# A change to a kernel

A Trainium2 kernel in Tile. Each change is traced through the code before it is run; then its result is given, and at the end why.

## The inputs

From the reference program:

~~~python
kernel_name = 'mk_adaln_d2_jaxref_r8_508d01'
~~~

The reference program's inputs, by name, type and shape:

~~~text
L0_attn_x: float32 [32, 256, 128]
L0_attn_Wq: float32 [128, 128]
L0_attn_bq: float32 [128]
L0_attn_Wk: float32 [128, 128]
L0_attn_bk: float32 [128]
L0_attn_Wv: float32 [128, 128]
L0_attn_bv: float32 [128]
L0_attn_Wo: float32 [128, 128]
L0_attn_bo: float32 [128]
L0_attn_slopes: float32 [16]
L0_ffn_router_weight: float32 [128, 16]
L0_ffn_gate_up_proj: float32 [16, 128, 128]
L0_ffn_gate_up_proj_bias: float32 [16, 128]
L0_ffn_down_proj: float32 [16, 64, 128]
L0_ffn_down_proj_bias: float32 [16, 128]
L0_c: float32 [32, 128]
L0_wmod: float32 [128, 768]
L1_attn_W_query: float32 [16, 128, 8]
L1_attn_W_key: float32 [16, 128, 8]
L1_attn_W_val: float32 [16, 128, 8]
L1_attn_W_out: float32 [16, 8, 128]
L1_ffn_router_w: float32 [16, 128]
L1_ffn_Wg: float32 [16, 128, 64]
L1_ffn_Wu: float32 [16, 128, 64]
L1_ffn_Wd: float32 [16, 64, 128]
L1_ffn_Sg: float32 [128, 256]
L1_ffn_Su: float32 [128, 256]
L1_ffn_Sd: float32 [256, 128]
L1_ffn_shared_gate_w: float32 [128, 1]
L1_c: float32 [32, 128]
L1_wmod: float32 [128, 768]
~~~

## The kernel

This version passes the check below.

~~~python
import math
from contextlib import ExitStack
import concourse.bass as bass
import concourse.tile as tile
from concourse import mybir
from concourse.masks import make_identity
from concourse._compat import with_exitstack
F32 = mybir.dt.float32
U32 = mybir.dt.uint32
AF = mybir.ActivationFunctionType
ALU = mybir.AluOpType
AX = mybir.AxisListType
PSUM = bass.MemoryType.PSUM
B, S, D = 32, 256, 128
H, HD = 16, 8
E, FI, FS = 16, 64, 256
EPS = 1e-5
P = 128
CB = 2
CT = CB * S
NT = CT // P
NCHUNK = B // CB
NQ = S // P
G, J, R = 4, 4, 32
R_ROW, R_COL = HD, HD + 1
NPAIR = E // 2
ALPHA, LIMIT = 1.702, 7.0
V_BQ, V_BK, V_SQ, V_SK, V_KONE, V_QONE, V_BO, V_BG, V_BU, V_SG = 0, 4, 8, 12, 16, 17, 18, 19, 27, 35
NVEC = 36
@with_exitstack
def two_layers(
    ctx: ExitStack,
    tc: tile.TileContext,
    x: bass.AP,
    cT0: bass.AP,
    cT1: bass.AP,
    wmod0: bass.AP,
    wmod1: bass.AP,
    vecs: bass.AP,
    bv: bass.AP,
    sel: bass.AP,
    wq0: bass.AP,
    wk0: bass.AP,
    wv0: bass.AP,
    wo0: bass.AP,
    wr0: bass.AP,
    wg0: bass.AP,
    wu0: bass.AP,
    wd0: bass.AP,
    bd0: bass.AP,
    wq1: bass.AP,
    wk1: bass.AP,
    wv1: bass.AP,
    wo1: bass.AP,
    wr1: bass.AP,
    wg1: bass.AP,
    wu1: bass.AP,
    wd1: bass.AP,
    sg1: bass.AP,
    su1: bass.AP,
    sd1: bass.AP,
    out: bass.AP,
):
    nc = tc.nc
    scale = 1.0 / math.sqrt(HD)
    const = ctx.enter_context(tc.tile_pool(name="const", bufs=1))
    def loaded(name, src, shape, eng=None):
        t = const.tile(shape, F32, tag=name, name=name)
        (eng or nc.sync).dma_start(t, src)
        return t
    xs = []
    def load_x(c):
        t = const.tile([P, NT, D], F32, tag=f"x{c}", name=f"x{c}")
        nc.sync.dma_start(t, x[c * CB : (c + 1) * CB].rearrange("b (t p) f -> p (b t) f", p=P))
        xs.append(t)
    load_x(0)
    vec = loaded("vec", vecs, [P, NVEC], nc.scalar)
    wq = [loaded("wq0", wq0, [P, G * P])]
    wk = [loaded("wk0", wk0, [P, G * P])]
    wv = [loaded("wv0", wv0, [P, D])]
    bvb = const.tile([P, D], F32, tag="bvb", name="bvb")
    nc.sync.dma_start(bvb, bv.partition_broadcast(P))
    wo = [loaded("wo0", wo0, [P, D])]
    wr = [loaded("wr0", wr0, [P, E])]
    for c in range(1, NCHUNK):
        load_x(c)
    sel_sb = loaded("sel", sel, [E, NPAIR * P])
    wg = [loaded("wg0", wg0, [P, E * FI])]
    wu = [loaded("wu0", wu0, [P, E * FI])]
    wd = [loaded("wd0", wd0, [P, NPAIR * D])]
    bd = loaded("bd0", bd0, [E, D])
    wq.append(loaded("wq1", wq1, [P, G * P]))
    wk.append(loaded("wk1", wk1, [P, G * P]))
    wv.append(loaded("wv1", wv1, [P, D]))
    wo.append(loaded("wo1", wo1, [P, D]))
    wr.append(loaded("wr1", wr1, [P, E]))
    wg.append(loaded("wg1", wg1, [P, E * FI]))
    wu.append(loaded("wu1", wu1, [P, E * FI]))
    wd.append(loaded("wd1", wd1, [P, NPAIR * D]))
    sg = loaded("sg1", sg1, [P, FS])
    su = loaded("su1", su1, [P, FS])
    sd = loaded("sd1", sd1, [P, 2, D])
    ident = const.tile([P, P], F32, tag="ident", name="ident")
    make_identity(nc, ident)
    mhalf = const.tile([P, NT], F32, tag="mhalf", name="mhalf")
    nc.gpsimd.memset(mhalf, -0.5)
    pos = const.tile([P, S], F32, tag="pos", name="pos")
    nc.gpsimd.iota(pos, [[1, S]], base=0, channel_multiplier=0, allow_small_or_imprecise_dtypes=True)
    iota_e = const.tile([P, NT, E], F32, tag="iota_e", name="iota_e")
    nc.gpsimd.iota(iota_e, [[0, NT], [1, E]], base=0, channel_multiplier=0, allow_small_or_imprecise_dtypes=True)
    vaug = []
    for i in range(2):
        t = const.tile([P, NQ, H, R], F32, tag=f"vaug{i}", name=f"vaug{i}")
        nc.gpsimd.memset(t, 0.0)
        nc.gpsimd.memset(t[:, :, :, HD : HD + 1], 1.0)
        vaug.append(t)
    mpad = []
    for g in range(G):
        t = const.tile([P, NQ, J, R], F32, tag=f"mpad{g}", name=f"mpad{g}")
        nc.gpsimd.memset(t, 0.0)
        mpad.append(t)
    nslope = const.tile([P, G], F32, tag="nslope", name="nslope")
    nc.vector.tensor_scalar(nslope, vec[:, V_SQ : V_SQ + G], -1.0, None, ALU.mult)
    bqs = const.tile([P, G], F32, tag="bqs", name="bqs")
    nc.vector.tensor_scalar(
        bqs, vec[:, V_BQ : V_BQ + G], scale, vec[:, V_QONE : V_QONE + 1], ALU.mult, ALU.add
    )
    bks = const.tile([P, G], F32, tag="bks", name="bks")
    nc.vector.tensor_scalar(
        bks, vec[:, V_BK : V_BK + G], vec[:, V_KONE : V_KONE + 1], None, ALU.add
    )
    qadd = const.tile([P, G, S], F32, tag="qadd", name="qadd")
    kadd = const.tile([P, G, S], F32, tag="kadd", name="kadd")
    for g in range(G):
        nc.vector.tensor_scalar(
            qadd[:, g, :], pos, nslope[:, g : g + 1], bqs[:, g : g + 1], ALU.mult, ALU.add
        )
        nc.vector.tensor_scalar(
            kadd[:, g, :], pos, vec[:, V_SK + g : V_SK + g + 1], bks[:, g : g + 1], ALU.mult, ALU.add
        )
    sgw = const.tile([P, P], F32, tag="sgw", name="sgw")
    nc.vector.tensor_copy(sgw, vec[:, V_SG : V_SG + 1].to_broadcast([P, P]))
    mods = []
    with tc.tile_pool(name="mod", bufs=2) as mp, tc.tile_pool(name="modp", bufs=2, space=PSUM) as mpp:
        for l in range(2):
            ct = mp.tile([P, B], F32, tag="ct", name=f"ct{l}")
            nc.scalar.dma_start(ct, (cT0, cT1)[l])
            wm = mp.tile([P, 6 * D], F32, tag="wm", name=f"wm{l}")
            nc.scalar.dma_start(wm, (wmod0, wmod1)[l])
            sig = mp.tile([P, B], F32, tag="sig", name=f"sig{l}")
            nc.scalar.activation(sig, ct, AF.Sigmoid)
            act = mp.tile([P, B], F32, tag="silu", name=f"silu{l}")
            nc.vector.tensor_tensor(act, ct, sig, ALU.mult)
            ps = mpp.tile([P, 6, B], F32, tag="ps", name=f"modps{l}")
            for k in range(6):
                nc.tensor.matmul(
                    ps[:, k, :], wm[:, k * D : (k + 1) * D], act, start=True, stop=True
                )
            m = const.tile([P, 6, B], F32, tag=f"mod{l}", name=f"mod{l}")
            nc.vector.tensor_copy(m, ps)
            for k in (1, 4):
                nc.vector.tensor_scalar(m[:, k, :], m[:, k, :], 1.0, None, ALU.add)
            for k in (2, 5):
                sgn = mp.tile([P, B], F32, tag="sgn", name=f"sgn{l}_{k}")
                nc.vector.tensor_scalar(sgn, m[:, k, :], 0.0, 2.0, ALU.is_ge, ALU.mult)
                neg = mp.tile([P, B], F32, tag="neg", name=f"neg{l}_{k}")
                nc.vector.tensor_scalar(neg, m[:, k, :], -1.0, 0.25, ALU.mult, ALU.max)
                mag = mp.tile([P, B], F32, tag="mag", name=f"mag{l}_{k}")
                nc.vector.tensor_tensor(mag, m[:, k, :], neg, ALU.max)
                nc.vector.scalar_tensor_tensor(m[:, k, :], sgn, -1.0, mag, ALU.add, ALU.mult)
            mods.append(m)
    gabo = const.tile([P, B], F32, tag="gabo", name="gabo")
    nc.vector.tensor_scalar(gabo, mods[0][:, 2, :], vec[:, V_BO : V_BO + 1], None, ALU.mult)
    h2s = [const.tile([P, CT], F32, tag=f"h2_{c}", name=f"h2_{c}") for c in range(NCHUNK)]
    scs = [const.tile([P, NT, E], F32, tag=f"sc_{c}", name=f"sc_{c}") for c in range(NCHUNK)]
    def per_seq(t, i):
        return t[:, i * S : (i + 1) * S]
    def norm_mod(c, l, k, hT, pools, u):
        work, small, mm = pools
        st = small.tile([P, NT, 6], F32, tag="st", name=f"st{u}")
        mv = small.tile([P, NT, 2], F32, tag="mv", name=f"mv{u}")
        for t in range(NT):
            nc.vector.bn_stats(st[:, t, :], xs[c][:, t, :])
            nc.vector.bn_aggr(mv[:, t, :], st[:, t, :])
        ve = small.tile([P, NT], F32, tag="ve", name=f"ve{u}")
        nc.vector.tensor_scalar(ve, mv[:, :, 1], EPS, None, ALU.add)
        rstd = small.tile([P, NT], F32, tag="rstd", name=f"rstd{u}")
        nc.gpsimd.tensor_tensor(rstd, ve, mhalf, ALU.pow)
        xn = work.tile([P, NT, D], F32, tag="xn", name=f"xn{u}")
        ps = mm.tile([P, CT], F32, tag="mm", name=f"xnT{u}")
        for t in range(NT):
            nc.vector.tensor_scalar(
                xn[:, t, :], xs[c][:, t, :], mv[:, t, 0:1], rstd[:, t : t + 1], ALU.subtract, ALU.mult
            )
            nc.tensor.transpose(ps[:, t * P : (t + 1) * P], xn[:, t, :], ident)
        for i in range(CB):
            b = c * CB + i
            nc.scalar.activation(
                per_seq(hT, i),
                per_seq(ps, i),
                AF.Identity,
                bias=mods[l][:, k, b : b + 1],
                scale=mods[l][:, k + 1, b : b + 1],
            )
    def residual(c, l, k, yT, bias, pools, u):
        work, _, mm = pools
        y2 = work.tile([P, CT], F32, tag="xn", name=f"y2{u}")
        for i in range(CB):
            b = c * CB + i
            nc.scalar.activation(
                per_seq(y2, i),
                per_seq(yT, i),
                AF.Identity,
                bias=0.0 if bias is None else bias[:, b : b + 1],
                scale=mods[l][:, k, b : b + 1],
            )
        back = mm.tile([P, NT, P], F32, tag="mm", name=f"back{u}")
        for t in range(NT):
            nc.tensor.transpose(back[:, t, :], y2[:, t * P : (t + 1) * P], ident)
        nc.vector.tensor_tensor(xs[c], back, xs[c], ALU.add)
    def router(c, l, pools, u):
        _, small, mm = pools
        lp = mm.tile([P, NT, E], F32, tag="mm", name=f"lp{u}")
        for t in range(NT):
            nc.tensor.matmul(
                lp[:, t, :], h2s[c][:, t * P : (t + 1) * P], wr[l], start=True, stop=True
            )
        val = small.tile([P, NT, E], F32, tag="val", name=f"val{u}")
        if l == 0:
            nc.vector.tensor_copy(val, lp)
        else:
            lg = small.tile([P, NT, E], F32, tag="lg", name=f"lg{u}")
            nc.vector.tensor_copy(lg, lp)
            mx = small.tile([P, NT, 1], F32, tag="mx", name=f"mx{u}")
            nc.vector.tensor_reduce(mx[:, :, 0], lg, AX.X, ALU.max)
            nc.vector.tensor_tensor(lg, lg, mx.to_broadcast([P, NT, E]), ALU.subtract)
            ex = small.tile([P, NT, E], F32, tag="ex", name=f"ex{u}")
            nc.scalar.activation(ex, lg, AF.Exp)
            sm = small.tile([P, NT, 1], F32, tag="sm", name=f"sm{u}")
            nc.vector.tensor_reduce(sm[:, :, 0], ex, AX.X, ALU.add)
            nc.vector.reciprocal(sm, sm)
            nc.vector.tensor_tensor(val, ex, sm.to_broadcast([P, NT, E]), ALU.mult)
        m8 = small.tile([P, NT, 8], F32, tag="m8", name=f"m8{u}")
        i8 = small.tile([P, NT, 8], U32, tag="i8", name=f"i8{u}")
        for t in range(NT):
            nc.vector.max(m8[:, t, :], val[:, t, :])
            nc.vector.max_index(i8[:, t, :], m8[:, t, :], val[:, t, :])
        ix = small.tile([P, NT, 2], F32, tag="ix", name=f"ix{u}")
        nc.vector.tensor_copy(ix, i8[:, :, 0:2])
        w = small.tile([P, NT, 2], F32, tag="w", name=f"w{u}")
        rs = small.tile([P, NT, 1], F32, tag="rs", name=f"rs{u}")
        if l == 0:
            d = small.tile([P, NT, 2], F32, tag="d", name=f"d{u}")
            nc.vector.tensor_tensor(
                d, m8[:, :, 0:2], m8[:, :, 0:1].to_broadcast([P, NT, 2]), ALU.subtract
            )
            top = small.tile([P, NT, 2], F32, tag="top", name=f"top{u}")
            nc.scalar.activation(top, d, AF.Exp)
        else:
            top = m8
        nc.vector.tensor_tensor(rs, top[:, :, 0:1], top[:, :, 1:2], ALU.add)
        nc.vector.reciprocal(rs, rs)
        nc.vector.tensor_tensor(w, top[:, :, 0:2], rs.to_broadcast([P, NT, 2]), ALU.mult)
        oh = [small.tile([P, NT, E], F32, tag=f"oh{n}", name=f"oh{n}{u}") for n in range(2)]
        for n in range(2):
            nc.vector.tensor_tensor(
                oh[n], iota_e, ix[:, :, n : n + 1].to_broadcast([P, NT, E]), ALU.is_equal
            )
            nc.gpsimd.tensor_tensor(
                oh[n], oh[n], w[:, :, n : n + 1].to_broadcast([P, NT, E]), ALU.mult
            )
        nc.gpsimd.tensor_tensor(scs[c], oh[0], oh[1], ALU.add)
    def attention_phase(l):
        with (
            tc.tile_pool(name=f"aw{l}", bufs=2) as work,
            tc.tile_pool(name=f"as{l}", bufs=2) as small,
            tc.tile_pool(name=f"ae{l}", bufs=3) as expp,
            tc.tile_pool(name=f"psc{l}", bufs=2, space=PSUM) as psc,
            tc.tile_pool(name=f"ppv{l}", bufs=2, space=PSUM) as ppv,
            tc.tile_pool(name=f"pmm{l}", bufs=2, space=PSUM) as mm,
        ):
            pools = (work, small, mm)
            def start(c):
                u = f"_a{l}_{c}"
                hT = work.tile([P, CT], F32, tag="hT", name=f"hT{u}")
                norm_mod(c, l, 0, hT, pools, u)
                qa = work.tile([P, G, CT], F32, tag="qa", name=f"qa{u}")
                ka = work.tile([P, G, CT], F32, tag="ka", name=f"ka{u}")
                for g in range(G):
                    for wt, to, add in ((wq, qa, qadd), (wk, ka, kadd)):
                        ps = mm.tile([P, CT], F32, tag="mm", name=f"qk{u}")
                        nc.tensor.matmul(
                            ps, wt[l][:, g * P : (g + 1) * P], hT, start=True, stop=True
                        )
                        mul = scale if to is qa else 1.0
                        if l == 0:
                            nc.vector.scalar_tensor_tensor(
                                to[:, g, :].rearrange("p (i s) -> p i s", i=CB),
                                ps.rearrange("p (i s) -> p i s", i=CB),
                                mul,
                                add[:, g : g + 1, :].to_broadcast([P, CB, S]),
                                ALU.mult,
                                ALU.add,
                            )
                        elif to is qa:
                            nc.scalar.mul(to[:, g, :], ps, mul)
                        else:
                            nc.scalar.activation(
                                to[:, g, :], ps, AF.Identity, bias=vec[:, V_KONE : V_KONE + 1]
                            )
                vp = mm.tile([P, NT, D], F32, tag="mm", name=f"vp{u}")
                for t in range(NT):
                    nc.tensor.matmul(
                        vp[:, t, :], hT[:, t * P : (t + 1) * P], wv[l], start=True, stop=True
                    )
                for i in range(CB):
                    for n in range(NQ):
                        to = vaug[i][:, n, :, 0:HD]
                        of = vp[:, i * NQ + n, :].rearrange("p (h d) -> p h d", h=H)
                        if l == 0:
                            nc.vector.tensor_tensor(
                                to, of, bvb.rearrange("p (h d) -> p h d", h=H), ALU.add
                            )
                        else:
                            nc.vector.tensor_copy(to, of)
                return qa, ka
            def maxima(qa, ka, i, g, half, u):
                sc = psc.tile([P, 2, NQ * S], F32, tag="sc", name=f"s1{u}_{g}_{half}")
                for n in range(NQ):
                    for jj in range(2):
                        r = slice((2 * half + jj) * R, (2 * half + jj + 1) * R)
                        q0 = i * S + n * P
                        nc.tensor.matmul(
                            sc[:, jj, n * S : (n + 1) * S],
                            qa[r, g, q0 : q0 + P],
                            ka[r, g, i * S : (i + 1) * S],
                            start=True,
                            stop=True,
                        )
                to = mpad[g][:, :, 2 * half : 2 * half + 2, R_ROW].rearrange("p n j -> p j n")
                nc.vector.tensor_reduce(
                    to, sc.rearrange("p j (n s) -> p j n s", n=NQ), AX.X, ALU.max, negate=True
                )
            def shifted(qa, i, g, u):
                ps = mm.tile([P, CT], F32, tag="mm", name=f"mT{u}_{g}")
                for n in range(NQ):
                    nc.tensor.transpose(
                        ps[:, n * P : (n + 1) * P], mpad[g][:, n].rearrange("p j r -> p (j r)"), ident
                    )
                q2 = work.tile([P, S], F32, tag="q2", name=f"q2{u}_{g}")
                nc.vector.tensor_tensor(q2, ps[:, :S], qa[:, g, i * S : (i + 1) * S], ALU.add)
                return q2
            def weigh(q2, ka, i, g, half, pv, u):
                sc = psc.tile([P, 2, NQ * S], F32, tag="sc", name=f"s2{u}_{g}_{half}")
                for n in range(NQ):
                    for jj in range(2):
                        r = slice((2 * half + jj) * R, (2 * half + jj + 1) * R)
                        k0 = i * S + n * P
                        nc.tensor.matmul(
                            sc[:, jj, n * S : (n + 1) * S],
                            ka[r, g, k0 : k0 + P],
                            q2[r, :],
                            start=True,
                            stop=True,
                        )
                ex = expp.tile([P, 2, NQ * S], F32, tag="ex", name=f"ex{u}_{g}_{half}")
                nc.scalar.activation(ex, sc, AF.Exp)
                for n in range(NQ):
                    for jj in range(2):
                        j = 2 * half + jj
                        nc.tensor.matmul(
                            pv[j * R : (j + 1) * R, g % 2, :],
                            vaug[i][:, n, g * J + j, :],
                            ex[:, jj, n * S : (n + 1) * S],
                            start=(n == 0),
                            stop=(n == NQ - 1),
                        )
            def attend(qa, ka, i, ctxT, u):
                cu = work.tile([P, G, S], F32, tag="cu", name=f"cu{u}")
                for half in range(2):
                    maxima(qa, ka, i, 0, half, u)
                pv = None
                for g in range(G):
                    q2 = shifted(qa, i, g, u)
                    if g % 2 == 0:
                        pv = ppv.tile([P, 2, S], F32, tag="pv", name=f"pv{u}_{g}")
                    for half in range(2):
                        if g + 1 < G:
                            maxima(qa, ka, i, g + 1, half, u)
                        weigh(q2, ka, i, g, half, pv, u)
                    if g % 2 == 1:
                        nc.scalar.copy(cu[:, g - 1 : g + 1, :], pv)
                cx = work.tile([P, NQ, D], F32, tag="cx", name=f"cx{u}")
                for n in range(NQ):
                    tp = mm.tile([P, H, R], F32, tag="mm", name=f"tp{u}_{n}")
                    for g in range(G):
                        nc.tensor.transpose(
                            tp[:, g * J : (g + 1) * J, :].rearrange("p j r -> p (j r)"),
                            cu[:, g, n * P : (n + 1) * P],
                            ident,
                        )
                    rec = small.tile([P, H, 1], F32, tag="rec", name=f"rec{u}_{n}")
                    nc.vector.reciprocal(rec, tp[:, :, HD : HD + 1])
                    nc.vector.tensor_tensor(
                        cx[:, n, :].rearrange("p (h d) -> p h d", h=H),
                        tp[:, :, 0:HD],
                        rec.to_broadcast([P, H, HD]),
                        ALU.mult,
                    )
                ps = mm.tile([P, CT], F32, tag="mm", name=f"cT{u}")
                for n in range(NQ):
                    nc.tensor.transpose(ps[:, n * P : (n + 1) * P], cx[:, n, :], ident)
                nc.scalar.copy(per_seq(ctxT, i), ps[:, :S])
            for c in range(NCHUNK):
                qa, ka = start(c)
                u = f"_a{l}_{c}"
                ctxT = work.tile([P, CT], F32, tag="ctxT", name=f"ctxT{u}")
                for i in range(CB):
                    attend(qa, ka, i, ctxT, f"{u}_{i}")
                yT = mm.tile([P, CT], F32, tag="mm", name=f"yT{u}")
                nc.tensor.matmul(yT, wo[l], ctxT, start=True, stop=True)
                residual(c, l, 2, yT, gabo if l == 0 else None, pools, u)
                norm_mod(c, l, 3, h2s[c], pools, f"_b{l}_{c}")
                router(c, l, pools, u)
    def expert_phase(l):
        with (
            tc.tile_pool(name=f"fw{l}", bufs=2) as work,
            tc.tile_pool(name=f"fe{l}", bufs=3) as ew,
            tc.tile_pool(name=f"pgu{l}", bufs=2, space=PSUM) as pgu,
            tc.tile_pool(name=f"po{l}", bufs=1, space=PSUM) as po,
            tc.tile_pool(name=f"pfm{l}", bufs=1, space=PSUM) as mm,
        ):
            pools = (work, None, mm)
            def up(wt, p, c, tag, u):
                ps = pgu.tile([P, CT], F32, tag=tag, name=f"{tag}{u}")
                nc.tensor.matmul(ps, wt[:, p * P : (p + 1) * P], h2s[c], start=True, stop=True)
                return ps
            def weight(p, scT, u):
                ps = pgu.tile([P, CT], F32, tag="bc", name=f"bc{u}")
                nc.tensor.matmul(ps, sel_sb[:, p * P : (p + 1) * P], scT, start=True, stop=True)
                return ps
            def pair_clamped(c, p, scT, u):
                gp = up(wg[0], p, c, "g", u)
                upp = up(wu[0], p, c, "u", u)
                bc = weight(p, scT, u)
                g1 = ew.tile([P, CT], F32, tag="g1", name=f"g1{u}")
                nc.vector.tensor_scalar(
                    g1, gp, vec[:, V_BG + p : V_BG + p + 1], LIMIT, ALU.add, ALU.min
                )
                s = ew.tile([P, CT], F32, tag="s", name=f"s{u}")
                nc.scalar.activation(s, g1, AF.Sigmoid, scale=ALPHA)
                u1 = ew.tile([P, CT], F32, tag="u1", name=f"u1{u}")
                nc.scalar.activation(u1, upp, AF.Identity, bias=vec[:, V_BU + p : V_BU + p + 1])
                nc.gpsimd.tensor_scalar(u1, u1, LIMIT, -LIMIT, ALU.min, ALU.max)
                nc.gpsimd.tensor_tensor(s, g1, s, ALU.mult)
                a = ew.tile([P, CT], F32, tag="a", name=f"a{u}")
                nc.vector.scalar_tensor_tensor(a, u1, 1.0, s, ALU.add, ALU.mult)
                nc.vector.tensor_tensor(a, bc, a, ALU.mult)
                return a
            def gated(wgt, wut, c, p, u):
                gp = up(wgt, p, c, "g", u)
                upp = up(wut, p, c, "u", u)
                s = ew.tile([P, CT], F32, tag="s", name=f"s{u}")
                nc.scalar.activation(s, gp, AF.Sigmoid)
                a = ew.tile([P, CT], F32, tag="a", name=f"a{u}")
                nc.vector.tensor_tensor(a, gp, s, ALU.mult)
                nc.vector.tensor_tensor(a, upp, a, ALU.mult)
                return a
            def pair_gated(c, p, scT, u):
                bc = weight(p, scT, u)
                a = gated(wg[1], wu[1], c, p, u)
                nc.vector.tensor_tensor(a, bc, a, ALU.mult)
                return a
            for c in range(NCHUNK):
                u = f"_f{l}_{c}"
                sp = mm.tile([P, CT], F32, tag="mm", name=f"sp{u}")
                for t in range(NT):
                    nc.tensor.transpose(sp[:E, t * P : (t + 1) * P], scs[c][:, t, :], ident)
                scT = work.tile([E, CT], F32, tag="scT", name=f"scT{u}")
                nc.scalar.copy(scT, sp[:E, :])
                oT = po.tile([P, CT], F32, tag="oT", name=f"oT{u}")
                if l == 0:
                    nc.tensor.matmul(oT, bd, scT, start=True, stop=False)
                else:
                    zp = pgu.tile([P, CT], F32, tag="bc", name=f"zp{u}")
                    nc.tensor.matmul(zp, sgw, h2s[c], start=True, stop=True)
                    z = work.tile([P, CT], F32, tag="z", name=f"z{u}")
                    nc.scalar.activation(z, zp, AF.Sigmoid)
                    for n in range(FS // P):
                        a = gated(sg, su, c, n, f"{u}_s{n}")
                        nc.gpsimd.tensor_tensor(a, a, z, ALU.mult)
                        nc.tensor.matmul(oT, sd[:, n, :], a, start=(n == 0), stop=False)
                for p in range(NPAIR):
                    a = (pair_clamped if l == 0 else pair_gated)(c, p, scT, f"{u}_{p}")
                    nc.tensor.matmul(
                        oT, wd[l][:, p * D : (p + 1) * D], a, start=False, stop=(p == NPAIR - 1)
                    )
                residual(c, l, 5, oT, None, pools, u)
                if l == 1:
                    nc.sync.dma_start(
                        out[c * CB : (c + 1) * CB].rearrange("b (t p) f -> p (b t) f", p=P), xs[c]
                    )
    for l in range(2):
        attention_phase(l)
        expert_phase(l)
def _laid_out(d):
    import numpy as np
    f = {k: np.asarray(v) for k, v in d.items()}
    c = np.ascontiguousarray
    def heads(w):
        o = np.zeros((w.shape[0], G, J, R), np.float32)
        o[..., :HD] = w.reshape(w.shape[0], G, J, HD)
        return o.reshape(w.shape[0], G * P)
    def rows(v):
        return heads(v[None]).reshape(G, P).T
    def at(r, v):
        o = np.zeros((J, R, G), np.float32)
        o[:, r, :] = np.broadcast_to(v, (H,)).reshape(G, J).T
        return o.reshape(P, G)
    def down(w):
        return c(w.reshape(NPAIR, 2 * FI, D).transpose(1, 0, 2)).reshape(P, NPAIR * D)
    def wide(w):
        return c(w.transpose(1, 0, 2)).reshape(D, -1)
    vec = np.zeros((P, NVEC), np.float32)
    vec[:, V_BQ : V_BQ + G] = rows(f["L0_attn_bq"])
    vec[:, V_BK : V_BK + G] = rows(f["L0_attn_bk"])
    vec[:, V_SQ : V_SQ + G] = at(R_ROW, f["L0_attn_slopes"])
    vec[:, V_SK : V_SK + G] = at(R_COL, f["L0_attn_slopes"])
    vec[:, V_KONE] = at(R_ROW, np.float32(1))[:, 0]
    vec[:, V_QONE] = at(R_COL, np.float32(1))[:, 0]
    vec[:, V_BO] = f["L0_attn_bo"]
    gub = f["L0_ffn_gate_up_proj_bias"]
    vec[:, V_BG : V_BG + NPAIR] = gub[:, ::2].reshape(NPAIR, P).T
    vec[:, V_BU : V_BU + NPAIR] = gub[:, 1::2].reshape(NPAIR, P).T
    vec[:, V_SG] = f["L1_ffn_shared_gate_w"][:, 0]
    sel = np.zeros((NPAIR, 2, FI, E), np.float32)
    for p in range(NPAIR):
        for e in range(2):
            sel[p, e, :, 2 * p + e] = 1.0
    gu = f["L0_ffn_gate_up_proj"]
    return {
        "x": c(f["L0_attn_x"]),
        "cT0": c(f["L0_c"].T),
        "cT1": c(f["L1_c"].T),
        "wmod0": c(f["L0_wmod"]),
        "wmod1": c(f["L1_wmod"]),
        "vecs": vec,
        "bv": c(f["L0_attn_bv"]),
        "sel": c(sel.reshape(NPAIR * P, E).T),
        "wq0": heads(c(f["L0_attn_Wq"].T)),
        "wk0": heads(c(f["L0_attn_Wk"].T)),
        "wv0": c(f["L0_attn_Wv"].T),
        "wo0": c(f["L0_attn_Wo"].T),
        "wr0": c(f["L0_ffn_router_weight"]),
        "wg0": wide(gu[:, :, ::2]),
        "wu0": wide(gu[:, :, 1::2]),
        "wd0": down(f["L0_ffn_down_proj"]),
        "bd0": c(f["L0_ffn_down_proj_bias"]),
        "wq1": heads(wide(f["L1_attn_W_query"])),
        "wk1": heads(wide(f["L1_attn_W_key"])),
        "wv1": wide(f["L1_attn_W_val"]),
        "wo1": c(f["L1_attn_W_out"].reshape(H * HD, D)),
        "wr1": c(f["L1_ffn_router_w"].T),
        "wg1": wide(f["L1_ffn_Wg"]),
        "wu1": wide(f["L1_ffn_Wu"]),
        "wd1": down(f["L1_ffn_Wd"]),
        "sg1": c(f["L1_ffn_Sg"]),
        "su1": c(f["L1_ffn_Su"]),
        "sd1": c(f["L1_ffn_Sd"].reshape(2, P, D).transpose(1, 0, 2)),
    }
def kernel(**inputs):
    import concourse.bacc as _bacc
    import concourse.tile as _tile
    from concourse import mybir as _mybir
    from concourse.bass_utils import run_bass_kernel_spmd as _run
    nc = _bacc.Bacc("TRN2", target_bir_lowering=False, num_devices=1)
    arrays, args = {}, {}
    for name, a in _laid_out(inputs).items():
        arrays[f"in_{name}_dram"] = a
        args[name] = nc.dram_tensor(
            f"in_{name}_dram", a.shape, _mybir.dt.from_np(a.dtype), kind="ExternalInput"
        ).ap()
    args["out"] = nc.dram_tensor("out_0_dram", (B, S, D), F32, kind="ExternalOutput").ap()
    with _tile.TileContext(nc) as tc:
        two_layers(tc, **args)
    r = _run(nc, [arrays], core_ids=[0])
    return r.results[0]["out_0_dram"]
~~~

## The check

Each version is built for the chip and then run in the instruction-level simulator with its race detector on. The run must end, and the outputs must be finite and agree with the reference within bounds. A version can fail by a data race, a semaphore race, a deadlock, NaN or inf, wrong values, a read of memory that it has not written, or a refusal by the build. The simulator fills memory that was never written with NaN and refuses most reads of bytes that still belong to an earlier tile. Tile gives a tile its slot at its first write; tiles of one tag take their slots in the order in which the code first writes them, while other ready work may be reordered; a deadlock over slots is found when the kernel is built.

## Change 1, to the kernel above

~~~diff
--- before.py
+++ after.py
@@ -21,12 +21,13 @@
 NT = CT // P
 NCHUNK = B // CB
 NQ = S // P
-G, J, R = 4, 4, 32
-R_ROW, R_COL = HD, HD + 1
+SG, J, A, R = 2, 4, 2, 32
+R_ROW, R_COL = A * HD, A * HD + 2
 NPAIR = E // 2
 ALPHA, LIMIT = 1.702, 7.0
-V_BQ, V_BK, V_SQ, V_SK, V_KONE, V_QONE, V_BO, V_BG, V_BU, V_SG = 0, 4, 8, 12, 16, 17, 18, 19, 27, 35
-NVEC = 36
+V_BQ, V_BK, V_SK, V_KONES, V_KMASK, V_KONE, V_QONE, V_BO = 0, 2, 4, 6, 7, 9, 11, 12
+V_BG, V_BU, V_SG = 13, 21, 29
+NVEC = 30
 @with_exitstack
 def two_layers(
     ctx: ExitStack,
@@ -75,8 +76,8 @@
         xs.append(t)
     load_x(0)
     vec = loaded("vec", vecs, [P, NVEC], nc.scalar)
-    wq = [loaded("wq0", wq0, [P, G * P])]
-    wk = [loaded("wk0", wk0, [P, G * P])]
+    wq = [loaded("wq0", wq0, [P, SG * P])]
+    wk = [loaded("wk0", wk0, [P, SG * P])]
     wv = [loaded("wv0", wv0, [P, D])]
     bvb = const.tile([P, D], F32, tag="bvb", name="bvb")
     nc.sync.dma_start(bvb, bv.partition_broadcast(P))
@@ -89,8 +90,8 @@
     wu = [loaded("wu0", wu0, [P, E * FI])]
     wd = [loaded("wd0", wd0, [P, NPAIR * D])]
     bd = loaded("bd0", bd0, [E, D])
-    wq.append(loaded("wq1", wq1, [P, G * P]))
-    wk.append(loaded("wk1", wk1, [P, G * P]))
+    wq.append(loaded("wq1", wq1, [P, SG * P]))
+    wk.append(loaded("wk1", wk1, [P, SG * P]))
     wv.append(loaded("wv1", wv1, [P, D]))
     wo.append(loaded("wo1", wo1, [P, D]))
     wr.append(loaded("wr1", wr1, [P, E]))
@@ -110,31 +111,26 @@
     nc.gpsimd.iota(iota_e, [[0, NT], [1, E]], base=0, channel_multiplier=0, allow_small_or_imprecise_dtypes=True)
     vaug = []
     for i in range(2):
-        t = const.tile([P, NQ, H, R], F32, tag=f"vaug{i}", name=f"vaug{i}")
+        t = const.tile([P, NT, SG * J, A, R], F32, tag=f"vaug{i}", name=f"vaug{i}")
         nc.gpsimd.memset(t, 0.0)
-        nc.gpsimd.memset(t[:, :, :, HD : HD + 1], 1.0)
+        for a in range(A):
+            nc.gpsimd.memset(t[:, :, :, a, R_ROW + a : R_ROW + a + 1], 1.0)
         vaug.append(t)
     mpad = []
-    for g in range(G):
-        t = const.tile([P, NQ, J, R], F32, tag=f"mpad{g}", name=f"mpad{g}")
+    for i in range(2):
+        t = const.tile([P, NQ, J, R], F32, tag=f"mpad{i}", name=f"mpad{i}")
         nc.gpsimd.memset(t, 0.0)
         mpad.append(t)
-    nslope = const.tile([P, G], F32, tag="nslope", name="nslope")
-    nc.vector.tensor_scalar(nslope, vec[:, V_SQ : V_SQ + G], -1.0, None, ALU.mult)
-    bqs = const.tile([P, G], F32, tag="bqs", name="bqs")
+    bqs = const.tile([P, SG], F32, tag="bqs", name="bqs")
     nc.vector.tensor_scalar(
-        bqs, vec[:, V_BQ : V_BQ + G], scale, vec[:, V_QONE : V_QONE + 1], ALU.mult, ALU.add
+        bqs, vec[:, V_BQ : V_BQ + SG], scale, vec[:, V_QONE : V_QONE + 1], ALU.mult, ALU.add
     )
-    bks = const.tile([P, G], F32, tag="bks", name="bks")
+    bks = const.tile([P, SG], F32, tag="bks", name="bks")
     nc.vector.tensor_scalar(
-        bks, vec[:, V_BK : V_BK + G], vec[:, V_KONE : V_KONE + 1], None, ALU.add
+        bks, vec[:, V_BK : V_BK + SG], vec[:, V_KONES : V_KONES + 1], None, ALU.add
     )
-    qadd = const.tile([P, G, S], F32, tag="qadd", name="qadd")
-    kadd = const.tile([P, G, S], F32, tag="kadd", name="kadd")
-    for g in range(G):
-        nc.vector.tensor_scalar(
-            qadd[:, g, :], pos, nslope[:, g : g + 1], bqs[:, g : g + 1], ALU.mult, ALU.add
-        )
+    kadd = const.tile([P, SG, S], F32, tag="kadd", name="kadd")
+    for g in range(SG):
         nc.vector.tensor_scalar(
             kadd[:, g, :], pos, vec[:, V_SK + g : V_SK + g + 1], bks[:, g : g + 1], ALU.mult, ALU.add
         )
@@ -274,154 +270,241 @@
         with (
             tc.tile_pool(name=f"aw{l}", bufs=2) as work,
             tc.tile_pool(name=f"as{l}", bufs=2) as small,
-            tc.tile_pool(name=f"ae{l}", bufs=3) as expp,
-            tc.tile_pool(name=f"psc{l}", bufs=2, space=PSUM) as psc,
-            tc.tile_pool(name=f"ppv{l}", bufs=2, space=PSUM) as ppv,
-            tc.tile_pool(name=f"pmm{l}", bufs=2, space=PSUM) as mm,
+            tc.tile_pool(name=f"ae{l}", bufs=6) as expp,
+            tc.tile_pool(name=f"psc{l}", bufs=3, space=PSUM) as psc,
+            tc.tile_pool(name=f"ppv{l}", bufs=1, space=PSUM) as ppv,
+            tc.tile_pool(name=f"pmm{l}", bufs=1, space=PSUM) as mm,
+            tc.manual_schedule(engines={mybir.EngineType.PE}),
         ):
             pools = (work, small, mm)
-            def start(c):
+            qas, kas, q2s, exs, pvs, cus, ctxs = {}, {}, {}, {}, {}, {}, {}
+            def unit(t):
+                b, w = divmod(t, 4)
+                c, w2 = divmod(b, CB * SG)
+                return c, w2 // SG, w2 % SG, w // 2, w % 2
+            NU = NCHUNK * CB * SG * 4
+            def pre(c):
                 u = f"_a{l}_{c}"
                 hT = work.tile([P, CT], F32, tag="hT", name=f"hT{u}")
                 norm_mod(c, l, 0, hT, pools, u)
-                qa = work.tile([P, G, CT], F32, tag="qa", name=f"qa{u}")
-                ka = work.tile([P, G, CT], F32, tag="ka", name=f"ka{u}")
-                for g in range(G):
-                    for wt, to, add in ((wq, qa, qadd), (wk, ka, kadd)):
-                        ps = mm.tile([P, CT], F32, tag="mm", name=f"qk{u}")
-                        nc.tensor.matmul(
-                            ps, wt[l][:, g * P : (g + 1) * P], hT, start=True, stop=True
+                yield
+                qa = work.tile([P, SG, CT], F32, tag="qa", name=f"qa{u}")
+                ps = psc.tile([P, SG, CT], F32, tag="sc", name=f"qp{u}")
+                for g in range(SG):
+                    nc.tensor.matmul(
+                        ps[:, g, :], wq[l][:, g * P : (g + 1) * P], hT, start=True, stop=True
+                    )
+                if l == 0:
+                    for g in range(SG):
+                        nc.scalar.activation(
+                            qa[:, g, :], ps[:, g, :], AF.Identity, bias=bqs[:, g : g + 1], scale=scale
                         )
-                        mul = scale if to is qa else 1.0
-                        if l == 0:
-                            nc.vector.scalar_tensor_tensor(
-                                to[:, g, :].rearrange("p (i s) -> p i s", i=CB),
-                                ps.rearrange("p (i s) -> p i s", i=CB),
-                                mul,
-                                add[:, g : g + 1, :].to_broadcast([P, CB, S]),
-                                ALU.mult,
-                                ALU.add,
-                            )
-                        elif to is qa:
-                            nc.scalar.mul(to[:, g, :], ps, mul)
-                        else:
-                            nc.scalar.activation(
-                                to[:, g, :], ps, AF.Identity, bias=vec[:, V_KONE : V_KONE + 1]
-                            )
+                else:
+                    nc.scalar.mul(qa, ps, scale)
+                qas[c] = qa
+                yield
+                kr = work.tile([P, SG, CT], F32, tag="kr", name=f"kr{u}")
+                ka = work.tile([P, A, SG, CT], F32, tag="ka", name=f"ka{u}")
+                ps = psc.tile([P, SG, CT], F32, tag="sc", name=f"kp{u}")
+                for g in range(SG):
+                    nc.tensor.matmul(
+                        ps[:, g, :], wk[l][:, g * P : (g + 1) * P], hT, start=True, stop=True
+                    )
+                if l == 0:
+                    nc.vector.tensor_tensor(
+                        kr.rearrange("p g (i s) -> p g i s", i=CB),
+                        ps.rearrange("p g (i s) -> p g i s", i=CB),
+                        kadd.rearrange("p g (i s) -> p g i s", i=1).to_broadcast([P, SG, CB, S]),
+                        ALU.add,
+                    )
+                else:
+                    nc.scalar.copy(kr, ps)
+                for a in range(A):
+                    mask = vec[:, V_KMASK + a : V_KMASK + a + 1]
+                    if l == 0:
+                        nc.gpsimd.tensor_scalar(ka[:, a], kr, mask, None, ALU.mult)
+                    else:
+                        nc.gpsimd.tensor_scalar(
+                            ka[:, a], kr, mask, vec[:, V_KONE + a : V_KONE + a + 1], ALU.mult, ALU.add
+                        )
+                kas[c] = ka
+                yield
                 vp = mm.tile([P, NT, D], F32, tag="mm", name=f"vp{u}")
                 for t in range(NT):
                     nc.tensor.matmul(
                         vp[:, t, :], hT[:, t * P : (t + 1) * P], wv[l], start=True, stop=True
                     )
-                for i in range(CB):
-                    for n in range(NQ):
-                        to = vaug[i][:, n, :, 0:HD]
-                        of = vp[:, i * NQ + n, :].rearrange("p (h d) -> p h d", h=H)
-                        if l == 0:
-                            nc.vector.tensor_tensor(
-                                to, of, bvb.rearrange("p (h d) -> p h d", h=H), ALU.add
-                            )
-                        else:
-                            nc.vector.tensor_copy(to, of)
-                return qa, ka
-            def maxima(qa, ka, i, g, half, u):
-                sc = psc.tile([P, 2, NQ * S], F32, tag="sc", name=f"s1{u}_{g}_{half}")
+                for a in range(A):
+                    to = vaug[c % 2][:, :, :, a, a * HD : (a + 1) * HD]
+                    of = vp.rearrange("p t (g a d) -> p t g a d", a=A, d=HD)[:, :, :, a, :]
+                    if l == 0:
+                        nc.vector.tensor_tensor(
+                            to,
+                            of,
+                            bvb.rearrange("p (t g a d) -> p t g a d", t=1, a=A, d=HD)[
+                                :, :, :, a, :
+                            ].to_broadcast([P, NT, SG * J, HD]),
+                            ALU.add,
+                        )
+                    else:
+                        nc.scalar.copy(to, of)
+                yield
+            def maxima_parts(t):
+                c, i, s, a, half = unit(t)
+                sc = psc.tile([P, 2, NQ * S], F32, tag="sc", name=f"s1_{l}_{t}")
+                todo = []
                 for n in range(NQ):
                     for jj in range(2):
                         r = slice((2 * half + jj) * R, (2 * half + jj + 1) * R)
                         q0 = i * S + n * P
-                        nc.tensor.matmul(
-                            sc[:, jj, n * S : (n + 1) * S],
-                            qa[r, g, q0 : q0 + P],
-                            ka[r, g, i * S : (i + 1) * S],
-                            start=True,
-                            stop=True,
+                        todo.append(
+                            (
+                                sc[:, jj, n * S : (n + 1) * S],
+                                qas[c][r, s, q0 : q0 + P],
+                                kas[c][r, a, s, i * S : (i + 1) * S],
+                            )
                         )
-                to = mpad[g][:, :, 2 * half : 2 * half + 2, R_ROW].rearrange("p n j -> p j n")
-                nc.vector.tensor_reduce(
-                    to, sc.rearrange("p j (n s) -> p j n s", n=NQ), AX.X, ALU.max, negate=True
-                )
-            def shifted(qa, i, g, u):
-                ps = mm.tile([P, CT], F32, tag="mm", name=f"mT{u}_{g}")
+                def after():
+                    to = mpad[(t // 4) % 2][:, :, 2 * half : 2 * half + 2, R_ROW + a]
+                    nc.vector.tensor_reduce(
+                        to.rearrange("p n j -> p j n"),
+                        sc.rearrange("p j (n s) -> p j n s", n=NQ),
+                        AX.X,
+                        ALU.max,
+                        negate=True,
+                    )
+                return todo, after
+            def shifted(b):
+                c, i, s, _, _ = unit(4 * b)
+                ps = mm.tile([P, CT], F32, tag="mm", name=f"mT_{l}_{b}")
                 for n in range(NQ):
                     nc.tensor.transpose(
-                        ps[:, n * P : (n + 1) * P], mpad[g][:, n].rearrange("p j r -> p (j r)"), ident
-                    )
-                q2 = work.tile([P, S], F32, tag="q2", name=f"q2{u}_{g}")
-                nc.vector.tensor_tensor(q2, ps[:, :S], qa[:, g, i * S : (i + 1) * S], ALU.add)
-                return q2
-            def weigh(q2, ka, i, g, half, pv, u):
-                sc = psc.tile([P, 2, NQ * S], F32, tag="sc", name=f"s2{u}_{g}_{half}")
+                        ps[:, n * P : (n + 1) * P],
+                        mpad[b % 2][:, n].rearrange("p j r -> p (j r)"),
+                        ident,
+                    )
+                q2 = work.tile([P, S], F32, tag="q2", name=f"q2_{l}_{b}")
+                nc.vector.tensor_tensor(q2, ps[:, :S], qas[c][:, s, i * S : (i + 1) * S], ALU.add)
+                q2s[b] = q2
+            def weigh_parts(t):
+                c, i, s, a, half = unit(t)
+                half = 1 - half
+                sc = psc.tile([P, 2, NQ * S], F32, tag="sc", name=f"s2_{l}_{t}")
+                todo = []
                 for n in range(NQ):
                     for jj in range(2):
                         r = slice((2 * half + jj) * R, (2 * half + jj + 1) * R)
                         k0 = i * S + n * P
+                        todo.append(
+                            (
+                                sc[:, jj, n * S : (n + 1) * S],
+                                kas[c][r, a, s, k0 : k0 + P],
+                                q2s[t // 4][r, :],
+                            )
+                        )
+                def after():
+                    ex = expp.tile([P, 2, NQ * S], F32, tag="ex", name=f"ex_{l}_{t}")
+                    nc.scalar.activation(ex, sc, AF.Exp)
+                    exs[t] = ex
+                return todo, after
+            def values(t):
+                c, i, s, a, _ = unit(t)
+                if s == 0 and a == 0:
+                    pvs[c, i] = ppv.tile([P, SG, S], F32, tag="pv", name=f"pv_{l}_{c}_{i}")
+                for n in range(NQ):
+                    for j in range(J):
+                        ex = exs[t if j < 2 else t - 1]
                         nc.tensor.matmul(
-                            sc[:, jj, n * S : (n + 1) * S],
-                            ka[r, g, k0 : k0 + P],
-                            q2[r, :],
-                            start=True,
-                            stop=True,
+                            pvs[c, i][j * R : (j + 1) * R, s, :],
+                            vaug[c % 2][:, i * NQ + n, s * J + j, a, :],
+                            ex[:, j % 2, n * S : (n + 1) * S],
+                            start=(a == 0 and n == 0),
+                            stop=(a == 1 and n == NQ - 1),
                         )
-                ex = expp.tile([P, 2, NQ * S], F32, tag="ex", name=f"ex{u}_{g}_{half}")
-                nc.scalar.activation(ex, sc, AF.Exp)
+            def post_seq(c, i):
+                u = f"_a{l}_{c}_{i}"
+                if i == 0:
+                    ctxs[c] = work.tile([P, CT], F32, tag="ctxT", name=f"ctxT_a{l}_{c}")
+                cu = work.tile([P, SG, S], F32, tag="cu", name=f"cu{u}")
+                nc.scalar.copy(cu, pvs[c, i])
+                cus[c, i] = cu
+            def post_seq_rest(c, i):
+                u = f"_a{l}_{c}_{i}"
+                cu = cus[c, i]
+                tp = mm.tile([P, NQ * SG * J, R], F32, tag="mm", name=f"tp{u}")
                 for n in range(NQ):
-                    for jj in range(2):
-                        j = 2 * half + jj
-                        nc.tensor.matmul(
-                            pv[j * R : (j + 1) * R, g % 2, :],
-                            vaug[i][:, n, g * J + j, :],
-                            ex[:, jj, n * S : (n + 1) * S],
-                            start=(n == 0),
-                            stop=(n == NQ - 1),
-                        )
-            def attend(qa, ka, i, ctxT, u):
-                cu = work.tile([P, G, S], F32, tag="cu", name=f"cu{u}")
-                for half in range(2):
-                    maxima(qa, ka, i, 0, half, u)
-                pv = None
-                for g in range(G):
-                    q2 = shifted(qa, i, g, u)
-                    if g % 2 == 0:
-                        pv = ppv.tile([P, 2, S], F32, tag="pv", name=f"pv{u}_{g}")
-                    for half in range(2):
-                        if g + 1 < G:
-                            maxima(qa, ka, i, g + 1, half, u)
-                        weigh(q2, ka, i, g, half, pv, u)
-                    if g % 2 == 1:
-                        nc.scalar.copy(cu[:, g - 1 : g + 1, :], pv)
-                cx = work.tile([P, NQ, D], F32, tag="cx", name=f"cx{u}")
-                for n in range(NQ):
-                    tp = mm.tile([P, H, R], F32, tag="mm", name=f"tp{u}_{n}")
-                    for g in range(G):
+                    for g in range(SG):
+                        m = (n * SG + g) * J
                         nc.tensor.transpose(
-                            tp[:, g * J : (g + 1) * J, :].rearrange("p j r -> p (j r)"),
+                            tp[:, m : m + J, :].rearrange("p j r -> p (j r)"),
                             cu[:, g, n * P : (n + 1) * P],
                             ident,
                         )
-                    rec = small.tile([P, H, 1], F32, tag="rec", name=f"rec{u}_{n}")
-                    nc.vector.reciprocal(rec, tp[:, :, HD : HD + 1])
-                    nc.vector.tensor_tensor(
-                        cx[:, n, :].rearrange("p (h d) -> p h d", h=H),
-                        tp[:, :, 0:HD],
-                        rec.to_broadcast([P, H, HD]),
-                        ALU.mult,
-                    )
+                rec = small.tile([P, NQ * SG * J, A, 1], F32, tag="rec", name=f"rec{u}")
+                nc.vector.reciprocal(rec[:, :, :, 0], tp[:, :, R_ROW : R_ROW + A])
+                cx = work.tile([P, NQ * SG * J, A, HD], F32, tag="cx", name=f"cx{u}")
+                nc.vector.tensor_tensor(
+                    cx,
+                    tp[:, :, 0 : A * HD].rearrange("p g (a d) -> p g a d", a=A),
+                    rec.to_broadcast([P, NQ * SG * J, A, HD]),
+                    ALU.mult,
+                )
+                yield
                 ps = mm.tile([P, CT], F32, tag="mm", name=f"cT{u}")
                 for n in range(NQ):
-                    nc.tensor.transpose(ps[:, n * P : (n + 1) * P], cx[:, n, :], ident)
-                nc.scalar.copy(per_seq(ctxT, i), ps[:, :S])
-            for c in range(NCHUNK):
-                qa, ka = start(c)
+                    nc.tensor.transpose(
+                        ps[:, n * P : (n + 1) * P],
+                        cx[:, n * SG * J : (n + 1) * SG * J].rearrange("p g a d -> p (g a d)"),
+                        ident,
+                    )
+                nc.scalar.copy(per_seq(ctxs[c], i), ps[:, :S])
+                yield
+            def post(c):
                 u = f"_a{l}_{c}"
-                ctxT = work.tile([P, CT], F32, tag="ctxT", name=f"ctxT{u}")
-                for i in range(CB):
-                    attend(qa, ka, i, ctxT, f"{u}_{i}")
                 yT = mm.tile([P, CT], F32, tag="mm", name=f"yT{u}")
-                nc.tensor.matmul(yT, wo[l], ctxT, start=True, stop=True)
+                nc.tensor.matmul(yT, wo[l], ctxs[c], start=True, stop=True)
                 residual(c, l, 2, yT, gabo if l == 0 else None, pools, u)
+                yield
                 norm_mod(c, l, 3, h2s[c], pools, f"_b{l}_{c}")
+                yield
                 router(c, l, pools, u)
+                yield
+            ahead = 6
+            for _ in pre(0):
+                pass
+            before, behind = [], []
+            def one(queue):
+                while queue:
+                    try:
+                        next(queue[0])
+                        return
+                    except StopIteration:
+                        queue.pop(0)
+            for t in range(-ahead, NU + 4):
+                if t >= 0 and t % 16 == 0 and t // 16 + 1 < NCHUNK:
+                    before.append(pre(t // 16 + 1))
+                m1, after1 = maxima_parts(t + ahead) if t + ahead < NU else ([], None)
+                m2, after2 = weigh_parts(t) if 0 <= t < NU else ([], None)
+                for n in range(NQ):
+                    for out_, lhs, rhs in m1[2 * n : 2 * n + 2] + m2[2 * n : 2 * n + 2]:
+                        nc.tensor.matmul(out_, lhs, rhs, start=True, stop=True)
+                if after1:
+                    after1()
+                if after2:
+                    after2()
+                if 1 <= t <= NU and (t - 1) % 2 == 1:
+                    values(t - 1)
+                    if (t - 1) % 8 == 7:
+                        c, i = unit(t - 1)[:2]
+                        post_seq(c, i)
+                        behind.append(post_seq_rest(c, i))
+                        if i == CB - 1:
+                            behind.append(post(c))
+                if (t + ahead) % 4 == 0 and 4 <= t + ahead <= NU:
+                    shifted((t + ahead) // 4 - 1)
+                one(before if before and t % 2 == 1 else behind)
+            while behind:
+                one(behind)
     def expert_phase(l):
         with (
             tc.tile_pool(name=f"fw{l}", bufs=2) as work,
@@ -508,26 +591,36 @@
     f = {k: np.asarray(v) for k, v in d.items()}
     c = np.ascontiguousarray
     def heads(w):
-        o = np.zeros((w.shape[0], G, J, R), np.float32)
-        o[..., :HD] = w.reshape(w.shape[0], G, J, HD)
-        return o.reshape(w.shape[0], G * P)
+        o = np.zeros((w.shape[0], SG, J, R), np.float32)
+        o[..., : A * HD] = w.reshape(w.shape[0], SG, J, A * HD)
+        return o.reshape(w.shape[0], SG * P)
     def rows(v):
-        return heads(v[None]).reshape(G, P).T
-    def at(r, v):
-        o = np.zeros((J, R, G), np.float32)
-        o[:, r, :] = np.broadcast_to(v, (H,)).reshape(G, J).T
-        return o.reshape(P, G)
+        return heads(v[None]).reshape(SG, P).T
+    def at(r, v, of=range(A)):
+        o = np.zeros((J, R, SG), np.float32)
+        v = np.broadcast_to(v, (H,)).reshape(SG, J, A)
+        for a in of:
+            o[:, r + a, :] = v[:, :, a].T
+        return o.reshape(P, SG)
+    def mask(a):
+        o = np.zeros((J, R), np.float32)
+        o[:, a * HD : (a + 1) * HD] = 1.0
+        o[:, [R_ROW + a, R_COL + a]] = 1.0
+        return o.reshape(P)
     def down(w):
         return c(w.reshape(NPAIR, 2 * FI, D).transpose(1, 0, 2)).reshape(P, NPAIR * D)
     def wide(w):
         return c(w.transpose(1, 0, 2)).reshape(D, -1)
     vec = np.zeros((P, NVEC), np.float32)
-    vec[:, V_BQ : V_BQ + G] = rows(f["L0_attn_bq"])
-    vec[:, V_BK : V_BK + G] = rows(f["L0_attn_bk"])
-    vec[:, V_SQ : V_SQ + G] = at(R_ROW, f["L0_attn_slopes"])
-    vec[:, V_SK : V_SK + G] = at(R_COL, f["L0_attn_slopes"])
-    vec[:, V_KONE] = at(R_ROW, np.float32(1))[:, 0]
-    vec[:, V_QONE] = at(R_COL, np.float32(1))[:, 0]
+    one = np.float32(1)
+    vec[:, V_BQ : V_BQ + SG] = rows(f["L0_attn_bq"])
+    vec[:, V_BK : V_BK + SG] = rows(f["L0_attn_bk"])
+    vec[:, V_SK : V_SK + SG] = at(R_COL, f["L0_attn_slopes"])
+    vec[:, V_KONES] = at(R_ROW, one)[:, 0]
+    for a in range(A):
+        vec[:, V_KMASK + a] = mask(a)
+        vec[:, V_KONE + a] = at(R_ROW, one, [a])[:, 0]
+    vec[:, V_QONE] = at(R_COL, one)[:, 0]
     vec[:, V_BO] = f["L0_attn_bo"]
     gub = f["L0_ffn_gate_up_proj_bias"]
     vec[:, V_BG : V_BG + NPAIR] = gub[:, ::2].reshape(NPAIR, P).T
~~~

### Trace

1. The diff in order.
 - Constants: `G, J, R` becomes `SG, J, A, R = 2, 4, 2, 32`. `R_ROW` is 16 and `R_COL` is 18. The `V_*` columns are renumbered and NVEC is 30.
 - `wq`/`wk` tiles shrink to [P, 256].
 - `vaug` becomes [P, 4, 8, 2, 32] with ones at row 16+a. `mpad` goes from four tiles to two. `nslope` and `qadd` go, and `kadd` halves.
 - Pools: `ae` goes from 3 to 6 bufs, `psc` from 2 to 3, `ppv` and `pmm` to 1. PE gets `tc.manual_schedule`.
 - The attention body becomes a software pipeline with generators `pre`, `post_seq_rest` and `post`, plus new tags `kr` and `ka` (with an A axis).
 - `_laid_out` gets new `heads`, `at` and `mask`.

2. Vector columns. BQ 0-1, BK 2-3, SK 4-5, KONES 6, KMASK 7-8, KONE 9-10, QONE 11, BO 12, BG 13-20, BU 21-28, SG 29. Nothing overlaps, and 30 columns suffice. `at` reshapes 16 heads as (SG, J, A), so head = (s*4+j)*2+a. `heads` puts 16 dims per 32-row strip in the same order, and V uses "(g a d)". These agree.

3. Is the dropped `-slope*qpos` term a change of value? It is constant along keys. The row maximum is taken over scores that include `slope*kpos`, and its negation lands in row 16+a, so the constant cancels in the softmax. In layer 0, `qa` is 0 in rows 16-17 and 1 in rows 18-19. `ka[:, a]` keeps only head a's dims, row 16+a (one) and row 18+a (slope). In layer 1, `kr*mask + V_KONE+a` supplies the one in row 16+a. The algebra closes.

4. PSUM space. `psc` is [P, 2, 512] fp32, two banks, times 3 gives 6. `ppv` is [P, 2, 256], one bank. `mm` is one bank; `tp` is 16*32*4 = 2048 bytes, exactly one. The total is 8 banks, which is all of them.

5. Unit order. `unit(t)` gives 16 trips per chunk, and NU = 16*2*2*4 = 256.
 - First trip, t=-6: `maxima_parts(0)`, with `pre(0)` already drained.
 - t=-2: `(t+6)%4==0` and t+6=4, so `shifted(0)` runs. Maxima 0..3 were issued at t=-6..-3; trip -2 writes `mpad[1]`, which is unit 4's buffer, so `mpad[0]` is intact.
 - t=0: weigh 0 reads `q2s[0]`, which exists.
 - Middle, t=16c: `pre(c+1)` is queued. It runs at 16c+1, +3, +5 and +7. Maxima of chunk c+1 begin at 16c+10, when `qas` and `kas` are set.
 - Last: t=250 calls `shifted(63)`, t=256 calls `values(255)`, and the `while behind` loop finishes the rest.

6. Does `values` choose the right exponent tile? `weigh_parts` flips half, so even t holds j=2,3 and odd t holds j=0,1. `exs[t if j < 2 else t - 1]` with odd t matches, as does `ex[:, j % 2]`. It closes.

7. Accumulation in `pv`. For each quadrant j and each s, start occurs at a=0, n=0 and stop at a=1, n=1. The s=1 start clears bits of the whole bank in that quadrant, but the s=0 group is already complete. The zero region the Trainium skill's PSUM page gives, bank times written quadrants, leaves the other j alone.

8. Row tiles in one bank. In an `sc` tile, bank jj receives only row strip 2*half+jj. The interleaved `m1` and `m2` go to different tiles, so two row tiles never share a live bank.

9. Slots under PE program order. With one `mm` buffer, each user (xnT, vp, mT, tp, cT, yT, back, lp) is fully read before the next is first written; yT is read into y2 before `back`. `psc` holds s1 and s2 with one spare; each is freed by its own reduce or exp, which needs no later PE work. `qa` of chunk c+1 is written at 16c+3, and the last reader of chunk c-1 was at 16c-6. `ka` of c+1 is at 16c+5, and chunk c-1's last weigh was at 16c-1. `vaug` parity is safe: rewritten at 16c+7, last read at 16c. No cycle appears.

10. Operand shapes. The `kr` add is [P,2,2,256] against a size-1 axis broadcast, and the V copy is [P,4,8,8] on both sides. GpSimd reads only `kr`, in SBUF. Nothing breaks in partition step or memory.

11. SBUF space. `ae` doubles, `ka` keeps full size with `kr` added, and `vaug` doubles, so the sum is needed, in bytes per partition. Const:
 - xs 16*2048 = 32768; h2s 32768; scs 4096, giving 69632.
 - wq/wk 4*1024, wv/wo 4*512, bvb 512, wr 128, giving 6784.
 - sel 4096; wg/wu 4*4096 = 16384; wd 8192; bd 512; sg/su 2048; sd 1024, giving 32256.
 - vaug: 4*8*2*32*4 = 8192, twice, 16384; mpad 2048; kadd 2048, giving 20480.
 - ident 512, pos 1024, iota_e 256, sgw 512, mods 1536, gabo 128, vec about 128, mhalf/bqs/bks about 96, giving 4192.
 - Sum: 133344.

12. Attention pools.
 - `aw`: hT 2048, xn 2048, qa 4096, kr 4096, ka 8192, q2 1024, ctxT 2048, cu 2048, cx 1024 = 26624, times 2 = 53248.
 - `as` about 2000 times 2, roughly 4000 in layer 1 and less in layer 0 (about 3500).
 - `ae`: 2*512*4 = 4096, times 6 = 24576.
 - Total: 133344 + 53248 + 24576 = 211168 before `as`, and about 214700 to 215200 with it.

13. Against the limit. The Trainium skill's SBUF page gives 224 KiB active less a 16 KiB descriptor scratch, about 208 KiB = 212992 bytes. The new version exceeds that by roughly 1.7 to 2.2 KiB. Check the method on the passing kernel: const about 137500 (wq/wk 8192, vaug 8192, mpad 4096, qadd+kadd 8192), `aw` 28672*2 = 57344, `as` about 3900, `ae` 12288, total about 211000. That fits under 212992, so the method agrees with a version that builds, with under 2 KiB to spare.

14. Can anything give bytes back? The `mod` pool is closed before attention and the expert pools are opened after it, so neither is counted. `y2` shares tag `xn`. Every const tag is distinct with bufs=1, and x, h2 and scs are live through both layers. No counted item is double. Unpadded small tiles in `as` still come to about 1900 bytes per buffer in layer 1, and about 1830 are left in all (212992 - 211168), against two buffers needed. The overflow stands.

15. Weighing. Indices, masks, accumulation, slot order and banks all close. The one failure met is the SBUF total of the attention phase, found when pools are placed at build, before anything runs. The remaining doubt is the exact usable limit, since the margin is about 2 KiB. The forecast is a build refusal for lack of space.

Verdict before the run: the build refuses it (chance of passing: 17 in 100).

### Result

The version was refused by the build.

~~~text
ValueError: Not enough space for pool "ae0" with 24 kb per partition, max_allocated=0 in MemoryType.SB. There was 22.6875 kb per partition left
  Pool allocated at kernel.py:273
  line 678, in kernel: two_layers(tc, **args)
~~~

## Trying a fix

Steps 11 to 13 found this: pool `ae0` asks 24 kb, six 4 kb `ex` tiles, and 22.6875 kb is left, 1.3125 kb short. `bufs=6` set it off. A repair must drop one tile; at most three are needed, since `values` consumes a pair every second trip.

~~~diff
--- before.py
+++ after.py
@@ -271,5 +271,5 @@
             tc.tile_pool(name=f"aw{l}", bufs=2) as work,
             tc.tile_pool(name=f"as{l}", bufs=2) as small,
-            tc.tile_pool(name=f"ae{l}", bufs=6) as expp,
+            tc.tile_pool(name=f"ae{l}", bufs=5) as expp,
             tc.tile_pool(name=f"psc{l}", bufs=3, space=PSUM) as psc,
             tc.tile_pool(name=f"ppv{l}", bufs=1, space=PSUM) as ppv,
~~~

Five tiles take 20 kb of the 22.6875. In layer 1 the router's `lg`, `ex`, `mx` and `sm` replace `d` and `top`, about 1 kb more over two buffers, so `ae1` still fits. `ex` of trip t needs one of the five slots free; the tile of t-5 is last read by `values` at trip t-4 or t-3, earlier on PE, so no slot cycle. The remaining risk is a fault that the build had not yet reached, such as in the PE schedule. Chance of passing: 85 in 100.

The patched version passed the check.

The pass confirms that five `ex` slots fit in both layers and that the pipeline runs with them; the patched version was not run on a chip. It cures the fault for the check and gives up one `ex` slot of lookahead. "A repair must drop one tile" is false: moving `kr` to a pool with one buffer would free 4096 bytes and keep six slots, though no run tested that.

## Why change 1 failed

The deciding rule comes from the message: a pool must fit in the bytes left when it is opened, and here that means slots times tile size. Before the change `ae` had three slots, 12288 bytes, and fitted. The change shrank `const` by about 4160 bytes and `aw` by 4096, less than the 12288 that it added to `ae`; the net growth of about 4 KiB is more than the kernel before had free.

On a chip. The build refuses this version, so no program exists and nothing reaches a chip.

The trace in hindsight. Steps 11 to 13 decided it, adding the pools in bytes and reaching the real cause.

False steps:
- Step 1, "new tags `kr` and `ka`": only `kr` is new; the old kernel already had tag `ka`.
- Step 10, "GpSimd reads only `kr`": the same `nc.gpsimd.tensor_scalar` calls also read columns of `vec` (`mask`, and in layer 1 the `V_KONE` column); these lie in SBUF too, so the step's conclusion holds.
- Step 12, "less in layer 0 (about 3500)": with small tiles padded to 32 bytes the sum is 1504 × 2 = 3008, so its low total of 214700 should be 214176.
- Step 13, "exceeds that by roughly 1.7 to 2.2 KiB": the message gives 1344 bytes for `ae0`, about 1.3 KiB; layer 1, not reached by the failing version, would be short by 2368. Against step 13's limit of 212992 the corrected total of 214176 is only 1184 bytes over, so 160 bytes more were taken or unavailable than the trace counted.

The result settles step 15's doubt whether the margin was enough for a refusal. The pass of the patched version also supports steps 2 to 10 in the simulator, apart from the slips named above.

To carry over. When a change deepens a pool or enlarges its tiles, add every pool open at that point in bytes, per layer, including what the same change shrinks or adds elsewhere. Compare each pool's slots times tile size, summed over its tags, with what is left when it opens, for the pools opened after the changed one too.
